# A change to a kernel

A Trainium2 kernel in raw Bass. Each change is traced through the code before it is run; then its result is given, and at the end why.

## The inputs

The reference program's inputs, by name, type and shape:

~~~text
x: float32 [3125, 256]
src: int32 [53125]
dst: int32 [53125]
L0_gnn_W: float32 [256, 256]
L0_gnn_b: float32 [256]
L0_mix_Wqkv: float32 [768, 256]
L0_mix_ln1_g: float32 [256]
L0_mix_ln1_b: float32 [256]
L0_mix_W1: float32 [256, 256]
L0_mix_b1: float32 [256]
L0_mix_W2: float32 [256, 256]
L0_mix_b2: float32 [256]
L0_mix_ln2_g: float32 [256]
L0_mix_ln2_b: float32 [256]
L0_ffn_Wr: float32 [256, 8]
L0_ffn_br: float32 [8]
L0_ffn_ln_g: float32 [8, 256]
L0_ffn_ln_b: float32 [8, 256]
L0_ffn_W1: float32 [8, 256, 1024]
L0_ffn_b1: float32 [8, 1024]
L0_ffn_W2: float32 [8, 1024, 256]
L0_ffn_b2: float32 [8, 256]
~~~

## The kernel

This version passes the check below. Parts that the changes do not touch are left out, as marked.

~~~python
from contextlib import ExitStack
import concourse.bass as bass
from concourse import mybir
ALU = mybir.AluOpType
ACT = mybir.ActivationFunctionType
AX = mybir.AxisListType
F32 = mybir.dt.float32
BF16 = mybir.dt.bfloat16
I32 = mybir.dt.int32
ds = bass.ds
P = 128
class Chain:
    def __init__(self, engine, sem, base=0):
        self.engine, self.sem, self.base, self.n = engine, sem, base, 0
    def link(self, ins):
        ins.then_inc(self.sem, 1)
        self.n += 1
        self.engine.wait_ge(self.sem, self.base + self.n)
    def count(self, ins):
        ins.then_inc(self.sem, 1)
        self.n += 1
def gps_layer(nc, x, src, dst, gnn_w, gnn_b, wqkv_t, ln1_g, ln1_b, w1_t, b1, w2_t, b2, ln2_g, ln2_b,
              wr, br, ffn_g, ffn_b, ffn_w1, ffn_b1, ffn_w2, ffn_b2, out):
    N, D = x.shape
    EDGES = src.shape[0]
    H = 8
    HD = D // H
    E, _, F = ffn_w1.shape
    EPS = 1e-5
    EPS_ATTN = 1e-6
    KC = D // P
    FC = F // P
    NT = -(-N // P)
    TAIL = N - (NT - 1) * P
    NP_ = NT * P
    HALF = NT // 2
    assert NT % 2 == 1 and KC == 2 and TAIL <= 64
    EP = 125
    EC = EDGES // EP
    CH = 85
    NCH = EC // CH
    assert EP * EC == EDGES and CH * NCH == EC
    DBITS = 12
    SC = 512
    PAD_KEY = float(NP_ << DBITS)
    ET = -(-EDGES // P)
    STEPS = ET + NT - 1
    R = 8
    GROUPS = STEPS // R
    assert STEPS % R == 0 and GROUPS > 2 * NT and GROUPS % 2 == 1 and (NP_ << DBITS) < 1 << 24 and NP_ <= 1 << DBITS
    PC = -(-STEPS // P)
    XT = -(-(2 * N) // P) + E - 1
    XT += XT % 2
    SLOTS = XT * P
    with ExitStack() as ctx:
        def sb(name, shape, dt=F32):
            return ctx.enter_context(nc.sbuf_tensor(name, shape, dt))
        def sem(name):
            return ctx.enter_context(nc.semaphore(name))
        def sems(name, n=2):
            return [sem(f"{name}{i}") for i in range(n)]
        y_table = nc.dram_tensor("y_table", [NP_, D], F32, kind="Internal").ap()
        x2_rows = nc.dram_tensor("x2_rows", [NP_, D], F32, kind="Internal").ap()
        path_dram = nc.dram_tensor("path_dram", [1, PC * P], I32, kind="Internal").ap()
        moe_in = nc.dram_tensor("moe_in", [SLOTS, D], F32, kind="Internal").ap()
        moe_out = nc.dram_tensor("moe_out", [SLOTS, D], F32, kind="Internal").ap()
# ... lines 67 to 69 left out
        def carve(arena, at, n, dt=F32):
            v = arena[:, at:at + n]
            return v if dt == F32 else v.bitcast(dt)
        LO_F, HI_F = CH * P // 2, -(-CH * NT // 2)
# ... lines 74 to 85 left out
        exp_q = [carve(arena_a, at + b * D, D) for b in range(2)]; at += 2 * D
        rel_k = [carve(arena_a, at + b * D, D) for b in range(2)]; at += 2 * D
        rel_q = [carve(arena_a, at + b * D, D) for b in range(2)]; at += 2 * D
        VW = P + 4
# ... lines 90 to 104 left out
        H_AT = E * FC * D + E * F - NT * D
# ... lines 106 to 115 left out
        for _ in range(4):
# ... lines 117 to 142 left out
        SETS = 5
# ... lines 144 to 158 left out
        mv = sb("mv", [P, NT, 2])
        rstd = sb("rstd", [P, NT])
        nw_v = sb("nw_v", [P, NT])
        nw_i = sb("nw_i", [P, NT], I32)
        nw_a = sb("nw_a", [P, NT])
# ... lines 164 to 166 left out
        stats_flat = stats[:, :, :].rearrange("p t six -> p (t six)")
        mv_flat = mv[:, :, :].rearrange("p t two -> p (t two)")
        kvbd = sb("kvbd", [P, KC, VW])
        zden = sb("zden", [P, 2, H])
        g1_col = sb("g1_col", [P, KC])
        o1_col = sb("o1_col", [P, KC])
        b1_col = sb("b1_col", [P, KC])
        wr_sb = sb("wr_sb", [P, KC, E])
        br_r = sb("br_r", [P, E])
        eg_col = sb("eg_col", [P, E * KC])
        eb_col = sb("eb_col", [P, E * KC])
        NE = NT * E
        logit = sb("logit", [P, NE])
        prob = sb("prob", [P, NE])
        hot1 = sb("hot1", [P, NE])
        hot2 = sb("hot2", [P, NE])
        rt_a = sb("rt_a", [P, NE])
        rt_b = sb("rt_b", [P, NE])
        rank_w = sb("rank_w", [P, NE])
        valid = sb("valid", [P, NE])
        c_m = sb("c_m", [P, NT])
        shift = slot_f = sb("slot_f", [P, NT])
        c_s = sb("c_s", [P, NT])
        p_1 = sb("p_1", [P, NT])
        p_2 = sb("p_2", [P, NT])
        wt_1 = sb("wt_1", [P, NT])
        wt_2 = sb("wt_2", [P, NT])
        slot_1 = sb("slot_1", [P, NT], I32)
        slot_2 = sb("slot_2", [P, NT], I32)
        e_f = sb("e_f", [P, E])
        e_cum = sb("e_cum", [P, E])
        e_base = sb("e_base", [P, E])
        e_i = sb("e_i", [P, E], I32)
        xt_iota = carve(arena_w, 6144, XT * E)[0:1]
        xt_cmp = carve(arena_w, 6144 + XT * E, XT * E)[0:1]
        xt_f = sb("xt_f", [1, XT])
        expert_of = sb("expert_of", [1, XT + 2], I32)
        const_end = sb("const_end", [1, 2])
        ps = ctx.enter_context(nc.psum_tensor("ps", [P, 8, 512], F32))
        s_edges = sem("s_edges"); s_x = sem("s_x"); s_wts = sem("s_wts"); s_reps = sem("s_reps")
        s_const = sem("s_const"); s_pool = sem("s_pool"); s_hzero = sem("s_hzero")
        s_dve0 = sem("s_dve0")
        oh_ready = sems("oh_ready"); oh_used = sems("oh_used"); s_deg = sem("s_deg")
        s_ln = sem("s_ln"); s_dinv = sem("s_dinv"); s_y = sem("s_y"); s_ytab = sem("s_ytab")
        s_sort = sem("s_sort"); s_turned = sem("s_turned")
        s_path = sem("s_path"); s_last = sem("s_last"); s_tiles = sem("s_tiles"); s_pdram = sem("s_pdram")
        s_prow = sem("s_prow")
        m_tp = sems("m_tp"); m_nT = sems("m_nT"); m_qkv = sems("m_qkv"); m_exp = sems("m_exp")
        m_phi = sems("m_phi"); m_kv = sems("m_kv"); s_vone = sem("s_vone"); s_bd = sem("s_bd")
        a_num = sems("a_num"); a_x1 = sems("a_x1"); a_tp = sems("a_tp"); a_x1T = sems("a_x1T")
        a_h = sems("a_h"); a_hT = sems("a_hT"); a_y = sems("a_y"); a_out = sems("a_out")
        s_tile = sem("s_tile"); s_xn = sem("s_xn"); s_means = sem("s_means"); a_s = sems("a_s")
        idx_ready = sem("idx_ready"); gathered = sems("gathered", 2 * R)
        hot_ready = sem("hot_ready"); summed = sem("summed"); added = sem("added")
        c_sc = sems("c_sc"); c_tp = sems("c_tp"); c_T = sems("c_T"); c_mm = sems("c_mm")
        c_x = sems("c_x"); c_n = sem("c_n"); c_fifth = sem("c_fifth"); c_w = sem("c_w"); c_x2 = sems("c_x2"); c_x2o = sems("c_x2o")
        c_xt = sems("c_xt"); c_tp2 = sems("c_tp2"); c_T2 = sems("c_T2"); c_lg = sems("c_lg")
        c_lc = sems("c_lc")
        s_zero = sem("s_zero"); s_small = sem("s_small"); s_moe0 = sem("s_moe0"); s_bias = sem("s_bias")
        in_place = sems("in_place")
        s_route = sem("s_route"); s_exp = sem("s_exp")
        s_cnt = sem("s_cnt"); s_rank = sem("s_rank"); s_slot = sem("s_slot"); s_etab = sem("s_etab")
        s_scat = sem("s_scat"); s_w1 = sem("s_w1"); s_w2 = sem("s_w2")
        x_in = sems("x_in"); x_tp = sems("x_tp"); x_T = sems("x_T"); x_h = sems("x_h", 4)
        x_g = sems("x_g", 4); x_w1 = sems("x_w1"); x_y = sems("x_y"); x_yb = sems("x_yb"); x_out = sems("x_out")
        f_x = sems("f_x", SETS); f_y = sem("f_y"); f_out = sems("f_out", SETS)
        f_1, f_2 = gathered[0:SETS], gathered[R:R + SETS]
        F1_BASE, F2_BASE = 16 * (GROUPS - GROUPS // 2), 16 * (GROUPS // 2)
        def rep(v, n):
            return v.rearrange("(a n) -> a n", a=1).broadcast_to([P, n])
        def bank(k):
            return ps[:, k, :]
        PH_ROWS = 8
        turns = []
        def node_tiles(engine, body):
            body(0, 0, 0, False)
            body(0, 1, 1, False)
            with engine.Fori(1, HALF) as i:
                body(i, 0, i * 2, False)
                body(i, 1, i * 2 + 1, False)
            body(HALF, 0, NT - 1, True)
        def staggered(engine, front, back, peel=False):
            def turn(i, tail=False):
                front(i, 1, i * 2 + 1, False)
                back(i, 0, i * 2, False)
                front(i + 1, 0, i * 2 + 2, tail)
                back(i, 1, i * 2 + 1, False)
            front(0, 0, 0, False)
            turn(0)
            with engine.Fori(1, HALF - 1 if peel else HALF) as i:
                turn(i)
            if peel:
                turn(HALF - 1, True)
            back(HALF, 0, NT - 1, True)
        def repeat(engine, n, body):
            body(0)
            with engine.Fori(1, n) as i:
                body(i)
        def step_sum(u):
            return ps[:, 4 + u // 2, (u % 2) * D:(u % 2 + 1) * D]
        def i_is_late(t):
            return not (isinstance(t, int) and t == 0)
        block = ctx.enter_context(nc.Block())
        @block.vector
        def _(dve):
            V = nc.vector
            ch = Chain(dve, s_dve0)
            def inv_sqrt(c, dst, var, eps):
                c.link(V.tensor_scalar(nw_v[:, :], var, eps, None, ALU.add))
                c.link(V.tensor_single_scalar(nw_i[:, :], nw_v[:, :].bitcast(I32), 1, ALU.logical_shift_right))
                c.link(V.tensor_scalar(dst[:, :].bitcast(I32), nw_i[:, :], -1.0, float(0x5F3759DF), ALU.mult, ALU.add))
                for _ in range(4):
                    c.link(V.tensor_tensor(nw_a[:, :], dst[:, :], dst[:, :], ALU.mult))
                    c.link(V.tensor_tensor(nw_a[:, :], nw_a[:, :], nw_v[:, :], ALU.mult))
                    c.link(V.tensor_scalar(nw_a[:, :], nw_a[:, :], -0.5, 1.5, ALU.mult, ALU.add))
                    c.link(V.tensor_tensor(dst[:, :], dst[:, :], nw_a[:, :], ALU.mult))
            V.memset(rows_s[0], PAD_KEY).then_inc(s_sort, 1)
            V.memset(kvbd[:, :, :], 0.0).then_inc(s_bd, 1)
            dve.wait_ge(s_edges, 32)
            dve.wait_ge(s_sort, 1)
            V.scalar_tensor_tensor(out=rows_s[0][0:EP, 0:EC], in0=src_i[0:EP, :], scalar=float(1 << DBITS),
                                   in1=dst_e[0:EP, :], op0=ALU.mult, op1=ALU.add).then_inc(s_sort, 1)
            n_sort = [2]
            cur = [0, 0]
            def settle():
                dve.wait_ge(s_sort, n_sort[0])
            def exchange(which, dist):
                a = (rows_s, cols_s)[which]
                s = a[cur[which]].rearrange("p (a two d) -> p a two d", two=2, d=dist)
                o = a[1 - cur[which]].rearrange("p (a two d) -> p a two d", two=2, d=dist)
                V.tensor_tensor(o[:, :, 0, :], s[:, :, 0, :], s[:, :, 1, :], ALU.min).then_inc(s_sort, 1)
                V.tensor_tensor(o[:, :, 1, :], s[:, :, 0, :], s[:, :, 1, :], ALU.max).then_inc(s_sort, 1)
                n_sort[0] += 2
                settle()
                cur[which] = 1 - cur[which]
            def negate(view):
                V.tensor_scalar(view, view, -1.0, None, ALU.mult).then_inc(s_sort, 1)
                n_sort[0] += 1
                settle()
# ... lines 306 to 319 left out
            def half_view(a, h):
                return a.rearrange("p (a two h) -> p a two h", two=2, h=h)[:, :, 1, :]
            def mid_view(a, h):
                return a.rearrange("p (a q h) -> p a q h", q=4, h=h)[:, :, 1:3, :]
# ... lines 324 to 357 left out
            V.scalar_tensor_tensor(out=shift[:, :], in0=mv[:, :, 0], scalar=-1.0, in1=rstd[:, :],
                                   op0=ALU.mult, op1=ALU.mult).then_inc(s_means, 1)
            dve.wait_ge(s_deg, 1)
            ch.link(V.tensor_copy(deg[:, :], bank(7)[:, 0:NT]))
            ch.link(V.tensor_scalar(has[:, :], deg[:, :], 0.0, None, ALU.is_gt))
            ch.link(V.tensor_scalar(deg[:, :], deg[:, :], 1.0, None, ALU.max))
            inv_sqrt(ch, deg, deg[:, :], 0.0)
            V.tensor_tensor(dinv[:, :], deg[:, :], has[:, :], ALU.mult).then_inc(s_dinv, 1)
            turn(True)
            negate(half_view(cols_s[0], 4))
# ... lines 368 to 392 left out
            V.tensor_copy(tile_i[:, :], tile_f[:, :]).then_inc(s_tiles, 1)
            dve.wait_ge(m_kv[0], HALF + 1)
            dve.wait_ge(m_kv[1], HALF)
            dve.wait_ge(s_bd, 1)
            for c in range(KC):
# ... lines 398 to 402 left out
            def group_at(g):
                dve.reg_load(tiles, path[0:1, ds(g * R, R)])
                at_tile = [dve.snap(r, min_val=0, max_val=ET - 1) for r in tiles]
                at_block = [nc.s_assert_within(
                    dve.snap(g * R + u - at_tile[u]), 0, NT - 1,
                    skip_runtime_bounds_check_because="a step moves either the tile or the block on")
                            for u in range(R)]
                return at_tile, at_block
            def make_hots(g, half):
                at_tile, at_block = group_at(g)
                for u in range(R):
                    V.tensor_scalar(hot_of[half][u], iota[:, 0:P], block_at[:, ds(at_block[u], 1)],
                                    src_f[:, ds(at_tile[u], 1)], ALU.add, ALU.is_equal).then_inc(hot_ready, 1)
            def sum_rows(g):
                at_block = group_at(g)[1]
                for u in range(R):
                    if u == 0:
                        dve.wait_ge(summed, g * R + R)
                    if u > 1 or i_is_late(g):
                        dve.wait_ge(added, g * R + (u - 1))
                    block_h = (h_all, h_odd)[u % 2][:, ds(at_block[u] * D, D)]
                    V.tensor_tensor(block_h, block_h, step_sum(u), ALU.add).then_inc(added, 1)
            def moments(c, rows, t):
                c.count(V.bn_stats(stats_flat[:, ds(t * 6, 6)], rows))
            def keep(out_, in_):
                return V.tensor_scalar(out_, in_, 1.0, None, ALU.mult)
            def means(c):
                dve.wait_ge(s_tile, c.base)
                for t in range(NT):
                    last = V.bn_aggr(mv[:, t, :], stats[:, t, :])
                c.link(last)
                inv_sqrt(c, rstd, mv[:, :, 1], EPS)
            def normed(out_, in_, t):
                return V.tensor_scalar(out_, in_, mv_flat[:, ds(t * 2, 1)], rstd[:, ds(t, 1)],
                                       ALU.subtract, ALU.mult)
            def tile_of(a, t):
                return a[:, ds(t * D, D)]
            per = 5
            base = [0]
            def pass2(i, b, t, tail):
                if i_is_late(t):
                    sum_rows(t - 1)
# ... lines 445 to 477 left out
            base_x1 = base[0]
            def ffn_front(i, b, t, tail):
                dve.wait_ge(a_tp[b], i)
                normed(work[b][1], tile_of(xn_all, t), t).then_inc(a_x1[b], 1)
            def ffn_back(i, b, t, tail):
                sum_rows(t + (NT - 1))
                c = Chain(dve, s_tile, base_x1 + t * 2)
                w2 = work[b][2]
                dve.wait_ge(a_y[b], i + 1)
                c.link(V.tensor_tensor(w2, bank(2 + b)[:, 0:D], b2_r, ALU.add))
                keep(tile_of(xn_all, t), w2).then_inc(a_out[b], 1)
                moments(c, w2, t)
                make_hots(t + (NT + 1), b)
# ... lines 491 to 501 left out
            base_x2 = base[0]
            def combine_front(i, b, t, tail):
                normed(work[b][2], tile_of(xn_all, t), t).then_inc(c_n, 1)
            def combine_back(i, b, t, tail):
                c = Chain(dve, s_tile, base_x2 + t * 3)
                w0, w1, w2 = work[b]
                dve.wait_ge(c_fifth, t + 1)
                dve.wait_ge(c_x[b], i * 16 + 16)
                c.link(V.tensor_tensor(w0, w0, bank(4 + b)[:, 0:D], ALU.max))
                c.link(V.tensor_tensor(w0, w0, rows_g[b], ALU.add))
                dve.wait_ge(c_w, t + 1)
                dve.wait_ge(c_x2o[b], 16 * i)
                V.tensor_tensor(w1, w0, w2, ALU.add).then_inc(c_x2[b], 1)
                dve.wait_ge(c_x2[b], i + 1)
                keep(tile_of(h_all, t), w1)
                moments(c, w1, t)
            staggered(dve, combine_front, combine_back)
            base[0] += NT * 3
            c = Chain(dve, s_tile, base[0])
            means(c)
            base[0] += c.n
            base_xt = base[0]
            def route_front(i, b, t, tail):
                c = Chain(dve, s_tile, base_xt + t)
                w2 = work[b][2]
                dve.wait_ge(c_tp2[b], i)
                normed(w2, tile_of(h_all, t), t).then_inc(c_xt[b], 1)
                dve.wait_ge(c_xt[b], i + 1)
                keep(tile_of(h_all, t), w2)
                moments(c, w2, t)
            def route_back(i, b, t, tail):
                dve.wait_ge(c_lg[b], i + 1)
                V.tensor_tensor(logit[:, ds(t * E, E)], bank(6 + b)[:, 0:E], br_r[:, :],
                                ALU.add).then_inc(c_lc[b], 1)
            dve.wait_ge(s_small, 7 * 16)
            staggered(dve, route_front, route_back)
            base[0] += NT
            c = Chain(dve, s_tile, base[0])
            means(c)
            base[0] += c.n
            V.scalar_tensor_tensor(out=shift[:, :], in0=mv[:, :, 0], scalar=-1.0, in1=rstd[:, :],
                                   op0=ALU.mult, op1=ALU.mult).then_inc(s_means, 1)
            def te(a):
                return a.rearrange("p (t e) -> p t e", e=E)
            def over_e(a):
                return a[:, :].unsqueeze(2).broadcast_to([P, NT, E])
            def over_t(a):
                return a[:, :].unsqueeze(1).broadcast_to([P, NT, E])
            dve.wait_ge(c_lc[0], HALF + 1)
            dve.wait_ge(c_lc[1], HALF)
            ch.link(V.tensor_reduce(c_m[:, :], te(logit[:, :]), AX.X, ALU.max))
            V.tensor_tensor(te(logit[:, :]), te(logit[:, :]), over_e(c_m), ALU.subtract).then_inc(s_route, 1)
            dve.wait_ge(s_exp, 1)
            ch.link(V.tensor_reduce(c_s[:, :], te(prob[:, :]), AX.X, ALU.add))
            ch.link(V.reciprocal(c_s[:, :], c_s[:, :]))
            ch.link(V.tensor_tensor(te(prob[:, :]), te(prob[:, :]), over_e(c_s), ALU.mult))
            dve.wait_ge(s_const, 3)
            for p_k, hot in ((p_1, hot1), (p_2, hot2)):
                ch.link(V.tensor_reduce(p_k[:, :], te(prob[:, :]), AX.X, ALU.max))
                ch.link(V.tensor_tensor(te(rt_a[:, :]), te(prob[:, :]), over_e(p_k), ALU.is_equal))
                ch.link(V.tensor_tensor(rt_a[:, :], rt_a[:, :], rank_w[:, :], ALU.mult))
                ch.link(V.tensor_reduce(c_m[:, :], te(rt_a[:, :]), AX.X, ALU.max))
                ch.link(V.tensor_tensor(te(hot[:, :]), te(rt_a[:, :]), over_e(c_m), ALU.is_equal))
                if hot is hot1:
                    ch.link(V.scalar_tensor_tensor(out=prob[:, :], in0=hot[:, :], scalar=-2.0, in1=prob[:, :],
                                                   op0=ALU.mult, op1=ALU.add))
            ch.link(V.tensor_tensor(c_s[:, :], p_1[:, :], p_2[:, :], ALU.add))
            ch.link(V.reciprocal(c_s[:, :], c_s[:, :]))
            ch.link(V.tensor_tensor(wt_1[:, :], p_1[:, :], c_s[:, :], ALU.mult))
            ch.link(V.tensor_tensor(wt_2[:, :], p_2[:, :], c_s[:, :], ALU.mult))
            ch.link(V.tensor_tensor(rt_b[:, :], hot1[:, :], hot2[:, :], ALU.add))
            V.tensor_tensor(rt_b[:, :], rt_b[:, :], valid[:, :], ALU.mult).then_inc(s_cnt, 1)
            dve.wait_ge(s_rank, 1)
            ch.link(V.tensor_copy(rt_b[:, :], bank(1)[:, 0:NE]))
            for e in range(E):
                last = V.tensor_tensor_scan(te(rt_a[:, :])[:, :, e], ones_m[:, 0:NT], te(rt_b[:, :])[:, :, e],
                                            0.0, ALU.mult, ALU.add)
            ch.link(last)
            ch.link(V.tensor_copy(e_f[:, :], te(rt_a[:, :])[:, NT - 1, :]))
            ch.link(V.tensor_tensor(rt_a[:, :], rt_a[:, :], rt_b[:, :], ALU.subtract))
            ch.link(V.tensor_scalar(e_f[:, :], e_f[:, :], float(P - 1), None, ALU.add))
# ... lines 583 to 590 left out
            for hot, slot in ((hot1, slot_1), (hot2, slot_2)):
                ch.link(V.tensor_tensor(rt_b[:, :], hot[:, :], rt_a[:, :], ALU.mult))
                ch.link(V.tensor_reduce(slot_f[:, :], te(rt_b[:, :]), AX.X, ALU.add))
                V.tensor_copy(slot[:, :], slot_f[:, :]).then_inc(s_slot, 1)
                dve.wait_ge(s_slot, 1 if hot is hot1 else 2)
            ch.link(V.tensor_tensor(xt_cmp[:, :].rearrange("p (k e) -> p k e", e=E),
# ... lines 597 to 606 left out
            def copy_w1(e, b, i):
                dve.wait_ge(x_h[2 * b + 1], i)
                keep(w1_now[b], w1_all[:, ds(e * (KC * F), KC * F)]).then_inc(x_w1[b], 1)
            def evac_x(e, b, i):
                dve.wait_ge(x_tp[b], i + 1)
                for k in range(KC):
                    V.tensor_scalar(xeT[b][:, k * P:(k + 1) * P], bank(4)[:, k * P:(k + 1) * P],
                                    eg_col[:, ds(e * KC + k, 1)], eb_col[:, ds(e * KC + k, 1)],
                                    ALU.mult, ALU.add).then_inc(x_T[b], 1)
            def bias_y(e, b, i):
                dve.wait_ge(x_y[b], i + 1)
                dve.wait_ge(x_out[b], 16 * i)
                V.tensor_tensor(yt[b], bank(6 + b)[:, 0:D], b2_all[:, ds(e * D, D)], ALU.add).then_inc(x_yb[b], 1)
            def experts(regs, at):
                dve.reg_load(regs, expert_of[0:1, ds(at, len(regs))])
                return [dve.snap(r, min_val=0, max_val=E - 1) for r in regs]
# ... lines 623 to 626 left out
            def expert_tiles(i):
                es = experts(er, i * 2)
                for b in range(2):
                    copy_w1(es[2 + b], b, i + 1)
                    evac_x(es[2 + b], b, i + 1)
                    bias_y(es[b], b, i)
# ... lines 633 to 637 left out
            for t in range(NT):
# ... lines 639 to 642 left out
                V.scalar_tensor_tensor(out=fin_x[b][0:n], in0=fin_1[b][0:n], scalar=wt_1[0:n, t:t + 1],
                                       in1=fin_x[b][0:n], op0=ALU.mult, op1=ALU.add).then_inc(s_tile, 1)
                dve.wait_ge(s_tile, base_fin + t + 1)
                dve.wait_ge(f_2[b], F2_BASE + 16 * (i + 1))
                V.scalar_tensor_tensor(out=fin_x[b][0:n], in0=fin_2[b][0:n], scalar=wt_2[0:n, t:t + 1],
                                       in1=fin_x[b][0:n], op0=ALU.mult, op1=ALU.add).then_inc(f_y, 1)
        @block.tensor
        def _(pe):
            T = nc.tensor
# ... lines 652 to 661 left out
            def turn2(dst, rows, signal):
                for k in range(KC):
                    last = T.transpose(dst[:, k * P:(k + 1) * P], rows(k), ident[:, :])
                last.then_inc(signal, 1)
            def wkv(k, o, n):
                return wqkv_sb[:, k * 3 * D + o:k * 3 * D + o + n]
            def pass1_turn(t):
                i, b = t // 2, t % 2
                pe.wait_ge(in_place[b], i + 1)
                if t:
                    pe.wait_ge(m_nT[1 - b], i + b)
                turn2(bank(1), lambda k: work[b][0][:, k * P:(k + 1) * P], m_tp[b])
# ... lines 674 to 686 left out
            def pass1_back(t):
                i, b = t // 2, t % 2
                pe.wait_ge(m_phi[b], (i + 1) * 2)
                pe.wait_ge(m_exp[b], (i + 1) * 5)
                n = TAIL if t == NT - 1 else P
                for c in range(KC):
                    last = T.matmul(bank(6 + c)[:, 0:P + 1], rel_k[b][0:n, c * P:(c + 1) * P],
                                    v_ext[b][0:n, c * VW:c * VW + P + 1], start=False, stop=(t == NT - 1),
                                    skip_group_check=True)
                last.then_inc(m_kv[b], 1)
            fronts = [0]
            def pass1(n):
                for t in range(fronts[0], min(fronts[0] + n, NT)):
                    if t == 0:
                        pass1_turn(0)
                    if t + 1 < NT:
                        pass1_turn(t + 1)
                    pass1_front(t)
                    if t:
                        pass1_back(t - 1)
                    fronts[0] = t + 1
# ... lines 708 to 710 left out
            pe.wait_ge(s_vone, 2)
            for c in range(KC):
                T.matmul(bank(6 + c)[:, 0:P + 1], zero_w[:, 0:P], zero_w[:, 0:P + 1], start=True, stop=False,
                         skip_group_check=True)
            for k, (to_cols, live, count) in enumerate(turns):
                pe.wait_ge(s_sort, count)
                for c in range(4):
                    if to_cols:
                        blk = rows_s[live][:, c * P:(c + 1) * P]
                    else:
                        blk = cols_s[live].rearrange("q (p c) -> q c p", c=4)[:, c, :]
                    last = T.transpose(bank(0)[:, c * P:(c + 1) * P], blk, ident[:, :])
                last.then_inc(s_turned, 1)
                if k:
                    pass1(1 if to_cols else 2)
            pass1(NT)
            pe.wait_ge(s_path, 1)
            T.matmul(bank(0)[:, 0:ET - 1], last_m[:, :], end_f[:, 0:ET - 1], start=True,
                     stop=True).then_inc(s_last, 1)
            pass1_back(NT - 1)
            pe.wait_ge(s_reps, 4 * 16)
            def edge_steps(turn, half):
                g = turn * 2 + half
                for u in range(R):
                    pe.wait_ge(gathered[half * R + u], 16 * (turn + 1))
                    pe.wait_ge(hot_ready, g * R + u + 1)
                    if u % 2 == 0 and i_is_late(g):
                        pe.wait_ge(added, g * R + (u + 2 - R))
                    T.matmul(step_sum(u), hot_of[half][u], rows_of[half][u], start=True,
                             stop=True).then_inc(summed, 1)
            pe.wait_ge(s_bd, 1 + 8 * KC)
            def pass2(i, b, t, tail):
                pe.wait_ge(in_place[b], i + 1 + (HALF + 1 - b))
                pe.wait_ge(a_s[b], i)
                for c in range(KC):
                    last = T.matmul(bank(b)[:, c * VW:(c + 1) * VW], exp_q[b][:, c * P:(c + 1) * P],
                                    kvbd[:, c, :], start=True, stop=True)
                last.then_inc(a_num[b], 1)
                edge_steps(i, b)
            node_tiles(pe, pass2)
            def ffn_front(i, b, t, tail):
                pe.wait_ge(a_x1[b], i + 1)
                pe.wait_ge(a_x1T[1 - b], 2 * i + 2 * b)
                turn2(bank(0), lambda k: work[b][1][:, k * P:(k + 1) * P], a_tp[b])
                pe.wait_ge(a_x1T[b], 2 * (i + 1))
                pe.wait_ge(a_hT[1 - b], 2 * i + 2 * b)
                for o in range(KC):
                    for k in range(KC):
                        last = T.matmul(bank(1)[:, o * P:(o + 1) * P], w1_sb[:, k * D + o * P:k * D + (o + 1) * P],
                                        nT[b][:, k * P:(k + 1) * P], start=(k == 0), stop=(k == KC - 1))
                last.then_inc(a_h[b], 1)
            def ffn_back(i, b, t, tail):
                pe.wait_ge(a_hT[b], 2 * (i + 1))
                pe.wait_ge(a_out[b], i)
                for k in range(KC):
                    last = T.matmul(bank(2 + b)[:, 0:D], exp_k[b][:, k * P:(k + 1) * P],
                                    w2_sb[:, k * D:(k + 1) * D], start=(k == 0), stop=(k == KC - 1))
                    if k == 0:
                        for o in range(KC):
                            T.matmul(bank(2 + b)[:, o * P:(o + 1) * P], nT[b][:, o * P:(o + 1) * P],
                                     ident[:, :], start=False, stop=False)
                last.then_inc(a_y[b], 1)
                edge_steps(i + (HALF + b), 1 - b)
            staggered(pe, ffn_front, ffn_back)
            with pe.Fori(NT, (GROUPS - 1) // 2) as i:
                edge_steps(i, 0)
                edge_steps(i, 1)
            edge_steps(GROUPS // 2, 0)
            def combine_front(i, b, t, tail):
                pe.wait_ge(c_sc[b], 2 * (i + 1))
                pe.wait_ge(c_T[b], i)
                for k in range(KC):
                    for h in (exp_k[b], exp_q[b]):
                        last = T.matmul(bank(b)[:, k * P:(k + 1) * P], h[:, k * P:(k + 1) * P], ident[:, :],
                                        start=(h is exp_k[b]), stop=(h is exp_q[b]))
                last.then_inc(c_tp[b], 1)
            def combine_back(i, b, t, tail):
                pe.wait_ge(c_T[b], i + 1)
                pe.wait_ge(c_x2[b], i)
                T.matmul(bank(4 + b)[:, 0:D], ones_m[0:1, :], gb_r[0:1, :], start=True, stop=False)
                for k in range(KC):
                    last = T.matmul(bank(4 + b)[:, 0:D], nT[b][:, k * P:(k + 1) * P],
                                    gw_sb[:, k * D:(k + 1) * D], start=False, stop=(k == KC - 1))
                last.then_inc(c_mm[b], 1)
            def route_front(i, b, t, tail):
                pe.wait_ge(c_xt[b], i + 1)
                pe.wait_ge(c_T2[b], i)
                turn2(bank(2 + b), lambda k: work[b][2][:, k * P:(k + 1) * P], c_tp2[b])
            def route_back(i, b, t, tail):
                pe.wait_ge(c_T2[b], i + 1)
                pe.wait_ge(c_lc[b], i)
                for k in range(KC):
                    last = T.matmul(bank(6 + b)[:, 0:E], exp_q[b][:, k * P:(k + 1) * P], wr_sb[:, k, :],
                                    start=(k == 0), stop=(k == KC - 1))
                last.then_inc(c_lg[b], 1)
            pe.wait_ge(added, STEPS)
            staggered(pe, combine_front, combine_back)
            pe.wait_ge(s_small, 7 * 16)
            staggered(pe, route_front, route_back)
            pe.wait_ge(s_cnt, 1)
            T.matmul(bank(0)[:, 0:NE], below[:, :], rt_b[:, :], start=True, stop=True)
            T.matmul(bank(1)[:, 0:NE], ones_m[:, :], rt_b[:, :], start=True, stop=True).then_inc(s_rank, 1)
            pe.wait_ge(s_slot, 2)
            pe.wait_ge(s_etab, 2)
            er = [pe.alloc_register(f"pe_expert{n}") for n in range(2)]
            def turn_x(b, i, seen):
                pe.wait_ge(x_in[b], 16 * (i + 1))
                pe.wait_ge(x_T[1 - b], 2 * seen)
                turn2(bank(4), lambda k: xd[b][:, k * P:(k + 1) * P], x_tp[b])
            def first(b, i):
                pe.wait_ge(x_T[b], 2 * (i + 1))
                pe.wait_ge(x_w1[b], i + 1)
                for s in range(2):
                    pe.wait_ge(x_g[2 * b + s], 4 * i)
                    for f in range(4):
                        for k in range(KC):
                            at = k * F + (4 * s + f) * P
                            last = T.matmul(bank(2 * b + s)[:, f * P:(f + 1) * P], w1_now[b][:, at:at + P],
                                            xeT[b][:, k * P:(k + 1) * P], start=(k == 0), stop=(k == KC - 1))
                    last.then_inc(x_h[2 * b + s], 1)
            def second(e, b, i):
                pe.wait_ge(x_yb[b], i)
                for k in range(FC):
                    if k % 4 == 0:
                        pe.wait_ge(x_g[2 * b + k // 4], 4 * (i + 1))
                    last = T.matmul(bank(6 + b)[:, 0:D], hidT[b][:, k * P:(k + 1) * P],
                                    w2_all[:, ds(e * (FC * D) + k * D, D)], start=(k == 0), stop=(k == FC - 1))
                last.then_inc(x_y[b], 1)
            def experts(regs, at):
                pe.reg_load(regs, expert_of[0:1, ds(at, len(regs))])
                return [pe.snap(r, min_val=0, max_val=E - 1) for r in regs]
# ... lines 842 to 845 left out
            def expert_tiles(i):
                ea, eb = experts(er, i * 2)
                first(1, i)
                turn_x(0, i + 1, i + 1)
                second(ea, 0, i)
                first(0, i + 1)
                turn_x(1, i + 1, i + 2)
                second(eb, 1, i)
# ... lines 854 to 860 left out
        def _(act):
            A = nc.scalar
            act.wait_ge(s_means, 1)
            for t in range(NT):
                xt = xn_all[:, t * D:(t + 1) * D]
                last = A.activation(xt, xt, ACT.Identity, bias=shift[:, t:t + 1], scale=rstd[:, t:t + 1])
            last.then_inc(s_ln, 1)
            act.wait_ge(s_ln, 1)
            def pass1_front(i, b, t, tail):
                act.wait_ge(m_tp[b], i)
                A.activation(work[b][0], xn_all[:, ds(t * D, D)], ACT.Copy).then_inc(in_place[b], 1)
                A.activation(y_all[:, ds(t * D, D)], xn_all[:, ds(t * D, D)], ACT.Copy,
                             scale=dinv[:, ds(t, 1)]).then_inc(s_y, 1)
                act.wait_ge(m_tp[b], i + 1)
                act.wait_ge(m_qkv[b], i)
                A.activation(nT[b], bank(1)[:, 0:D], ACT.Copy).then_inc(m_nT[b], 1)
            def pass1_back(i, b, t, tail):
                act.wait_ge(m_qkv[b], i + 1)
                act.wait_ge(m_phi[b], 2 * i)
                act.wait_ge(m_kv[b], i)
                A.activation(exp_k[b], bank(2 + b)[:, 0:D], ACT.Exp).then_inc(m_exp[b], 1)
                A.activation(rel_k[b], bank(2 + b)[:, 0:D], ACT.Relu).then_inc(m_exp[b], 1)
                A.activation(exp_q[b], bank(4 + b)[:, 0:D], ACT.Exp).then_inc(m_exp[b], 1)
                A.activation(rel_q[b], bank(4 + b)[:, 0:D], ACT.Relu).then_inc(m_exp[b], 1)
                A.activation(v_ext[b].rearrange("p (c v) -> p c v", c=KC)[:, :, 0:P],
                             bank(2 + b)[:, D:2 * D].rearrange("p (c v) -> p c v", c=KC),
                             ACT.Copy).then_inc(m_exp[b], 1)
# ... lines 888 to 892 left out
            def indices(turn, half):
                g = turn * 2 + half
                act.reg_load(tiles, path[0:1, ds(g * R, R)])
                for u in range(R):
                    t = act.snap(tiles[u], min_val=0, max_val=ET - 1)
                    if i_is_late(turn):
                        act.wait_ge(gathered[half * R + u], 16 * turn)
                    A.activation(idx_g[:, half * R + u:half * R + u + 1], dst_i[:, ds(t, 1)],
                                 ACT.Copy).then_inc(idx_ready, 1)
            indices(0, 0)
            def pass2(i, b, t, tail):
                act.wait_ge(a_num[b], i)
                act.wait_ge(m_phi[b], 2 * (HALF + (1 - b)))
                A.activation(exp_q[b], qT_all[:, ds(t * D, D)], ACT.Copy).then_inc(in_place[b], 1)
                indices(i + b, 1 - b)
            node_tiles(act, pass2)
            def ffn(i, b, t, tail):
                act.wait_ge(a_tp[b], i + 1)
                act.wait_ge(a_y[b], i)
                for k in range(KC):
                    A.activation(nT[b][:, k * P:(k + 1) * P], bank(0)[:, k * P:(k + 1) * P], ACT.Identity,
                                 bias=o1_col[:, k:k + 1], scale=g1_col[:, k:k + 1]).then_inc(a_x1T[b], 1)
                act.wait_ge(a_h[b], i + 1)
                for o in range(KC):
                    A.activation(exp_k[b][:, o * P:(o + 1) * P], bank(1)[:, o * P:(o + 1) * P], ACT.Gelu,
                                 bias=b1_col[:, o:o + 1]).then_inc(a_hT[b], 1)
                indices(i + (HALF + 1), b)
            act.wait_ge(s_small, 7 * 16)
            node_tiles(act, ffn)
            for g in range(2 * NT + 1, GROUPS):
                indices(g // 2, g % 2)
            act.wait_ge(added, STEPS)
            def combine_front(i, b, t, tail):
                act.wait_ge(c_tp[b], i)
                for h, to in ((h_all, exp_k[b]), (h_odd, exp_q[b])):
                    A.activation(to, h[:, ds(t * D, D)], ACT.Copy, scale=dinv[:, ds(t, 1)]).then_inc(c_sc[b], 1)
            def fifth(b, count):
                act.wait_ge(c_mm[b], count)
                A.activation(work[b][0], bank(4 + b)[:, 0:D], ACT.Copy, scale=0.2).then_inc(c_fifth, 1)
            def combine_back(i, b, t, tail):
                act.wait_ge(c_tp[b], i + 1)
                A.activation(nT[b], bank(b)[:, 0:D], ACT.Copy).then_inc(c_T[b], 1)
                if i_is_late(t):
                    fifth(1 - b, i + b)
            def route_in(i, b, t, tail):
                act.wait_ge(c_tp2[b], i + 1)
                act.wait_ge(c_lg[b], i)
                A.activation(exp_q[b], bank(2 + b)[:, 0:D], ACT.Copy).then_inc(c_T2[b], 1)
            staggered(act, combine_front, combine_back)
            fifth(0, HALF + 1)
            node_tiles(act, route_in)
            act.wait_ge(s_means, 2)
            for t in range(NT):
                h = h_all[:, t * D:(t + 1) * D]
                A.activation(h, h, ACT.Identity, bias=shift[:, t:t + 1], scale=rstd[:, t:t + 1]).then_inc(s_xn, 1)
            act.wait_ge(s_route, 1)
            A.activation(prob[:, :], logit[:, :], ACT.Exp).then_inc(s_exp, 1)
            act.wait_ge(s_etab, 2)
            act.wait_ge(s_bias, 32)
            er = [act.alloc_register(f"act_expert{n}") for n in range(2)]
            def gelu(e, b, i):
                act.wait_ge(x_y[b], i)
                for s in range(2):
                    act.wait_ge(x_h[2 * b + s], i + 1)
                    for f in range(4):
                        c = 4 * s + f
                        A.activation(hidT[b][:, c * P:(c + 1) * P], bank(2 * b + s)[:, f * P:(f + 1) * P],
                                     ACT.Gelu, bias=b1_all[:, ds(e * FC + c, 1)]).then_inc(x_g[2 * b + s], 1)
            def expert_tiles(i):
                act.reg_load(er, expert_of[0:1, ds(i * 2, 2)])
                for b in range(2):
                    gelu(act.snap(er[b], min_val=0, max_val=E - 1), b, i)
            repeat(act, XT // 2, expert_tiles)
        @block.gpsimd
        def _(pool):
            G = nc.gpsimd
            ch = Chain(pool, s_pool)
            G.memset(xn_all[:, (NT - 1) * D:NT * D], 0.0).then_inc(s_hzero, 1)
            G.memset(zero_w, 0.0).then_inc(s_zero, 1)
# ... lines 972 to 1003 left out
            for t in range(NT):
# ... lines 1005 to 1007 left out
                pool.wait_ge(m_exp[b], i * 5 + 3)
                G.tensor_scalar(exp_q[b], exp_q[b], 1.0, None, ALU.min).then_inc(s_pool, 1)
                pool.wait_ge(s_pool, ch.n + 1)
                G.tensor_tensor(rel_k[b], exp_k[b], rel_k[b], ALU.add).then_inc(m_phi[b], 1)
                pool.wait_ge(m_exp[b], i * 5 + 4)
                pool.wait_ge(s_pool, ch.n + 2)
                G.tensor_tensor(qT_all[:, t * D:(t + 1) * D], exp_q[b], rel_q[b], ALU.add).then_inc(m_phi[b], 1)
                ch.n += 2
            pool.wait_ge(s_ytab, 32)
# ... lines 1017 to 1023 left out
            def gathers(turn, half):
                g = turn * 2 + half
                for u in range(R):
                    pool.wait_ge(idx_ready, g * R + u + 1)
                    if i_is_late(turn):
                        pool.wait_ge(summed, g * R + (u + 1 - 2 * R))
                    pool.reg_add(bound, zero_reg, NP_ - 1)
                    at = half * R + u
                    G.indirect_dma_start(out=rows_of[half][u], out_offset=None, in_=y_table,
                                         in_offset=bass.IndirectOffsetOnAxis(ap=idx_g[:, at:at + 1], axis=0),
                                         bounds_check=bound, oob_is_err=True).then_inc(gathered[at], 16)
            def two_groups(i):
                gathers(i, 0)
                gathers(i, 1)
            repeat(pool, GROUPS // 2, two_groups)
            gathers(GROUPS // 2, 0)
            def combine(i, b, t, tail):
                w2 = work[b][2]
                pool.wait_ge(c_n, t + 1)
                G.tensor_tensor(w2, w2, ln2g_r, ALU.mult).then_inc(s_pool, 1)
                pool.wait_ge(s_pool, t + (ch.n + 1))
                G.tensor_tensor(w2, w2, ln2b_r, ALU.add).then_inc(c_w, 1)
            node_tiles(pool, combine)
            pool.wait_ge(s_slot, 2)
            pool.wait_ge(s_xn, NT)
            for t in range(NT):
                n = TAIL if t == NT - 1 else P
# ... lines 1051 to 1068 left out
        def _(sp):
# ... lines 1070 to 1081 left out
            with nc.allow_non_contiguous_dma(reason="a few columns"):
                sp.dma_start(g1_col[:, :], ln1_g.rearrange("(k p) -> p k", p=P)).then_inc(s_small, 16)
                sp.dma_start(o1_col[:, :], ln1_b.rearrange("(k p) -> p k", p=P)).then_inc(s_small, 16)
                sp.dma_start(b1_col[:, :], b1.rearrange("(k p) -> p k", p=P)).then_inc(s_small, 16)
                sp.dma_start(eg_col[:, :], ffn_g.rearrange("e (k p) -> p (e k)", p=P)).then_inc(s_small, 16)
                sp.dma_start(eb_col[:, :], ffn_b.rearrange("e (k p) -> p (e k)", p=P)).then_inc(s_small, 16)
            sp.dma_start(wr_sb[:, :, :], wr.rearrange("(k p) e -> p k e", p=P)).then_inc(s_small, 16)
            sp.dma_start(br_r[:, :], rep(br, E)).then_inc(s_small, 16)
            sp.wait_ge(s_zero, 1)
            sp.dma_start(moe_in.rearrange("(p s) d -> p s d", p=P),
                         zero_w.unsqueeze(1).broadcast_to([P, XT, D])).then_inc(s_moe0, 16)
            for t0, t1 in ((0, 2 * NT // 3), (2 * NT // 3, NT)):
                sp.wait_ge(s_y, t1)
# ... lines 1095 to 1098 left out
                sp.dma_start(path_dram.rearrange("a (c p) -> p (a c)", p=P), tile_i[:, :]).then_inc(s_pdram, 16)
            sp.wait_ge(s_pdram, 16)
            sp.dma_start(path[:, :], path_dram).then_inc(s_prow, 16)
            def load_x(i, b, t, tail):
                n = TAIL if tail else P
                sp.wait_ge(c_x2[b], i)
                sp.dma_start(rows_g[b][0:n], x[ds(t * P, n), :]).then_inc(c_x[b], 16)
            def store_x2(i, b, t, tail):
                sp.wait_ge(c_x2[b], i + 1)
                sp.dma_start(x2_rows[ds(t * P, P), :], work[b][1]).then_inc(c_x2o[b], 16)
            sp.wait_ge(added, STEPS)
            staggered(sp, load_x, store_x2, peel=True)
            sp.wait_ge(c_n, NT)
            sp.dma_start(w2_all.rearrange("p (e k d) -> p e k d", e=E, k=FC),
                         ffn_w2.rearrange("e (k p) d -> p e k d", p=P)).then_inc(s_w2, 16)
            sp.wait_ge(c_lc[0], HALF + 1)
            sp.wait_ge(c_lc[1], HALF)
            sp.dma_start(w1_all.rearrange("p (e k f) -> p e k f", e=E, k=KC),
                         ffn_w1.rearrange("e (k p) f -> p e k f", p=P)).then_inc(s_w1, 16)
            sp.wait_ge(c_x2o[0], 16 * (HALF + 1))
            sp.wait_ge(c_x2o[1], 16 * HALF)
            sp.dma_start(b2_all, ffn_b2.rearrange("(a e) d -> a (e d)", a=1).broadcast_to([P, E * D])).then_inc(s_bias, 16)
            with nc.allow_non_contiguous_dma(reason="a few columns"):
                sp.dma_start(b1_all, ffn_b1.rearrange("e (k p) -> p (e k)", p=P)).then_inc(s_bias, 16)
            sp.wait_ge(s_scat, 2 * NT * 16)
            def load_xd(b, i):
                sp.wait_ge(x_tp[b], i)
                sp.dma_start(xd[b], moe_in[ds((i * 2 + b) * P, P), :]).then_inc(x_in[b], 16)
            def store_y(b, i):
                sp.wait_ge(x_yb[b], i + 1)
                sp.dma_start(moe_out[ds((i * 2 + b) * P, P), :], yt[b]).then_inc(x_out[b], 16)
            load_xd(0, 0)
            load_xd(1, 0)
            load_xd(0, 1)
            def expert_tiles(i):
                load_xd(1, i + 1)
                store_y(0, i)
                load_xd(0, i + 2)
                store_y(1, i)
# ... lines 1138 to 1146 left out
            def load_f(t):
                n = TAIL if t == NT - 1 else P
                b, i = t % SETS, t // SETS
                if i:
                    sp.wait_ge(f_out[b], 16 * i)
                sp.dma_start(fin_x[b][0:n], x2_rows[t * P:t * P + n, :]).then_inc(f_x[b], 16)
            AHEAD = SETS - 2
# ... lines 1154 to 1164 left out
_INS = ["x", "src", "dst", "L0_gnn_W", "L0_gnn_b", "L0_mix_Wqkv", "L0_mix_ln1_g", "L0_mix_ln1_b", "L0_mix_W1",
        "L0_mix_b1", "L0_mix_W2", "L0_mix_b2", "L0_mix_ln2_g", "L0_mix_ln2_b", "L0_ffn_Wr", "L0_ffn_br",
        "L0_ffn_ln_g", "L0_ffn_ln_b", "L0_ffn_W1", "L0_ffn_b1", "L0_ffn_W2", "L0_ffn_b2"]
_TRANSPOSED = {"L0_mix_Wqkv", "L0_mix_W1", "L0_mix_W2"}
def kernel(**inputs):
# ... lines 1170 to 1175 left out
    for name in _INS:
# ... lines 1177 to 1179 left out
        args.append(nc.dram_tensor(f"in_{name}", a.shape, _mybir.dt.from_np(a.dtype), kind="ExternalInput").ap())
    out = nc.dram_tensor("out_x", inputs["x"].shape, _mybir.dt.float32, kind="ExternalOutput").ap()
# ... lines 1182 to 1185 left out
~~~

## The check

Each version is built for the chip and then run in the instruction-level simulator with its race detector on. The run must end, and the outputs must be finite and agree with the reference within bounds. A version can fail by a data race, a semaphore race, a deadlock, NaN or inf, wrong values, a read of memory that it has not written, or a refusal by the build. The simulator fills memory that was never written with NaN and refuses most reads of bytes that still belong to an earlier tile. The race detector takes semaphore waits and drains, with what follows from them, as order. Queue order serves between TensorE's matmuls and transposes, except in the row-tile case below; on another engine it does not order a compute instruction's write after an earlier compute instruction's read, whatever the distance. It also counts as data races, when nothing orders them, two engines on one PSUM bank and 32-partition quadrant, reads included; two matmuls from different row tiles of one tiling mode into one bank and quadrant; and two Pool instructions in which different Q7 cores both read or both write the same 16 partitions, the cores being counted from each operand's start partition. A wait on an engine's compute instruction covers its earlier compute instructions. Most reads of SBUF or PSUM bytes last written under another tensor's name are refused, padding included.

## Change 1, to the kernel above

~~~diff
--- before.py
+++ after.py
@@ -220,8 +220,8 @@
         hot_ready = sem("hot_ready"); summed = sem("summed"); added = sem("added")
         c_sc = sems("c_sc"); c_tp = sems("c_tp"); c_T = sems("c_T"); c_mm = sems("c_mm")
         c_x = sems("c_x"); c_n = sem("c_n"); c_fifth = sem("c_fifth"); c_w = sem("c_w"); c_x2 = sems("c_x2"); c_x2o = sems("c_x2o")
-        c_xt = sems("c_xt"); c_tp2 = sems("c_tp2"); c_T2 = sems("c_T2"); c_lg = sems("c_lg")
-        c_lc = sems("c_lc")
+        c_xt = sems("c_xt"); c_tp2 = sems("c_tp2"); c_T2 = sems("c_T2"); c_lg = sem("c_lg")
+        c_lc = sem("c_lc")
         s_zero = sem("s_zero"); s_small = sem("s_small"); s_moe0 = sem("s_moe0"); s_bias = sem("s_bias")
         in_place = sems("in_place")
         s_route = sem("s_route"); s_exp = sem("s_exp")
@@ -275,7 +275,7 @@
                 c.link(V.tensor_scalar(nw_v[:, :], var, eps, None, ALU.add))
                 c.link(V.tensor_single_scalar(nw_i[:, :], nw_v[:, :].bitcast(I32), 1, ALU.logical_shift_right))
                 c.link(V.tensor_scalar(dst[:, :].bitcast(I32), nw_i[:, :], -1.0, float(0x5F3759DF), ALU.mult, ALU.add))
-                for _ in range(4):
+                for _ in range(3):
                     c.link(V.tensor_tensor(nw_a[:, :], dst[:, :], dst[:, :], ALU.mult))
                     c.link(V.tensor_tensor(nw_a[:, :], nw_a[:, :], nw_v[:, :], ALU.mult))
                     c.link(V.tensor_scalar(nw_a[:, :], nw_a[:, :], -0.5, 1.5, ALU.mult, ALU.add))
@@ -521,7 +521,7 @@
             means(c)
             base[0] += c.n
             base_xt = base[0]
-            def route_front(i, b, t, tail):
+            def route_in(i, b, t, tail):
                 c = Chain(dve, s_tile, base_xt + t)
                 w2 = work[b][2]
                 dve.wait_ge(c_tp2[b], i)
@@ -529,28 +529,26 @@
                 dve.wait_ge(c_xt[b], i + 1)
                 keep(tile_of(h_all, t), w2)
                 moments(c, w2, t)
-            def route_back(i, b, t, tail):
-                dve.wait_ge(c_lg[b], i + 1)
-                V.tensor_tensor(logit[:, ds(t * E, E)], bank(6 + b)[:, 0:E], br_r[:, :],
-                                ALU.add).then_inc(c_lc[b], 1)
-            dve.wait_ge(s_small, 7 * 16)
-            staggered(dve, route_front, route_back)
+            node_tiles(dve, route_in)
             base[0] += NT
-            c = Chain(dve, s_tile, base[0])
-            means(c)
-            base[0] += c.n
-            V.scalar_tensor_tensor(out=shift[:, :], in0=mv[:, :, 0], scalar=-1.0, in1=rstd[:, :],
-                                   op0=ALU.mult, op1=ALU.mult).then_inc(s_means, 1)
             def te(a):
                 return a.rearrange("p (t e) -> p t e", e=E)
             def over_e(a):
                 return a[:, :].unsqueeze(2).broadcast_to([P, NT, E])
             def over_t(a):
                 return a[:, :].unsqueeze(1).broadcast_to([P, NT, E])
-            dve.wait_ge(c_lc[0], HALF + 1)
-            dve.wait_ge(c_lc[1], HALF)
+            dve.wait_ge(s_small, 7 * 16)
+            dve.wait_ge(c_lg, NT)
+            V.tensor_tensor(te(logit[:, :]), te(bank(6)[:, 0:NE]),
+                            br_r[:, :].unsqueeze(1).broadcast_to([P, NT, E]), ALU.add).then_inc(c_lc, 1)
+            dve.wait_ge(c_lc, 1)
             ch.link(V.tensor_reduce(c_m[:, :], te(logit[:, :]), AX.X, ALU.max))
             V.tensor_tensor(te(logit[:, :]), te(logit[:, :]), over_e(c_m), ALU.subtract).then_inc(s_route, 1)
+            c = Chain(dve, s_tile, base[0])
+            means(c)
+            base[0] += c.n
+            V.scalar_tensor_tensor(out=shift[:, :], in0=mv[:, :, 0], scalar=-1.0, in1=rstd[:, :],
+                                   op0=ALU.mult, op1=ALU.mult).then_inc(s_means, 1)
             dve.wait_ge(s_exp, 1)
             ch.link(V.tensor_reduce(c_s[:, :], te(prob[:, :]), AX.X, ALU.add))
             ch.link(V.reciprocal(c_s[:, :], c_s[:, :]))
@@ -723,10 +721,10 @@
                 last.then_inc(s_turned, 1)
                 if k:
                     pass1(1 if to_cols else 2)
-            pass1(NT)
             pe.wait_ge(s_path, 1)
             T.matmul(bank(0)[:, 0:ET - 1], last_m[:, :], end_f[:, 0:ET - 1], start=True,
                      stop=True).then_inc(s_last, 1)
+            pass1(NT)
             pass1_back(NT - 1)
             pe.wait_ge(s_reps, 4 * 16)
             def edge_steps(turn, half):
@@ -798,11 +796,10 @@
                 turn2(bank(2 + b), lambda k: work[b][2][:, k * P:(k + 1) * P], c_tp2[b])
             def route_back(i, b, t, tail):
                 pe.wait_ge(c_T2[b], i + 1)
-                pe.wait_ge(c_lc[b], i)
                 for k in range(KC):
-                    last = T.matmul(bank(6 + b)[:, 0:E], exp_q[b][:, k * P:(k + 1) * P], wr_sb[:, k, :],
+                    last = T.matmul(bank(6)[:, ds(t * E, E)], exp_q[b][:, k * P:(k + 1) * P], wr_sb[:, k, :],
                                     start=(k == 0), stop=(k == KC - 1))
-                last.then_inc(c_lg[b], 1)
+                last.then_inc(c_lg, 1)
             pe.wait_ge(added, STEPS)
             staggered(pe, combine_front, combine_back)
             pe.wait_ge(s_small, 7 * 16)
@@ -936,17 +933,18 @@
                     fifth(1 - b, i + b)
             def route_in(i, b, t, tail):
                 act.wait_ge(c_tp2[b], i + 1)
-                act.wait_ge(c_lg[b], i)
+                if i_is_late(i):
+                    act.wait_ge(c_lg, t - 1)
                 A.activation(exp_q[b], bank(2 + b)[:, 0:D], ACT.Copy).then_inc(c_T2[b], 1)
             staggered(act, combine_front, combine_back)
             fifth(0, HALF + 1)
             node_tiles(act, route_in)
+            act.wait_ge(s_route, 1)
+            A.activation(prob[:, :], logit[:, :], ACT.Exp).then_inc(s_exp, 1)
             act.wait_ge(s_means, 2)
             for t in range(NT):
                 h = h_all[:, t * D:(t + 1) * D]
                 A.activation(h, h, ACT.Identity, bias=shift[:, t:t + 1], scale=rstd[:, t:t + 1]).then_inc(s_xn, 1)
-            act.wait_ge(s_route, 1)
-            A.activation(prob[:, :], logit[:, :], ACT.Exp).then_inc(s_exp, 1)
             act.wait_ge(s_etab, 2)
             act.wait_ge(s_bias, 32)
             er = [act.alloc_register(f"act_expert{n}") for n in range(2)]
@@ -1111,8 +1109,7 @@
             sp.wait_ge(c_n, NT)
             sp.dma_start(w2_all.rearrange("p (e k d) -> p e k d", e=E, k=FC),
                          ffn_w2.rearrange("e (k p) d -> p e k d", p=P)).then_inc(s_w2, 16)
-            sp.wait_ge(c_lc[0], HALF + 1)
-            sp.wait_ge(c_lc[1], HALF)
+            sp.wait_ge(c_lg, NT)
             sp.dma_start(w1_all.rearrange("p (e k f) -> p e k f", e=E, k=KC),
                          ffn_w1.rearrange("e (k p) f -> p e k f", p=P)).then_inc(s_w1, 16)
             sp.wait_ge(c_x2o[0], 16 * (HALF + 1))
~~~

### Trace

1. Hunks in order.
 - `c_lg` and `c_lc` become single semaphores.
 - `inv_sqrt` drops from 4 to 3 refinement rounds.
 - The DVE route loop becomes `route_in` under `node_tiles`. `route_back`, with its waits on `c_lg[b]`, is gone. One `tensor_tensor` over `bank(6)[:, 0:NE]` writes `logit`, and `means` moves after the `s_route` signal.
 - On PE, `pass1(NT)` moves behind the `s_last` matmul.
 - PE `route_back` writes `bank(6)[:, ds(t * E, E)]` and no longer waits on `c_lc`.
 - ACT `route_in` waits `c_lg` at `t - 1`, and the Exp moves before the `s_means` wait.
 - SP starts the `w1_all` load on `c_lg >= NT` instead of on both `c_lc` counts.

2. Newton rounds. The magic start is off by about 3.4 percent. One round leaves about 1.7e-3, two about 5e-6, and three reach fp32 rounding. Chains count by `c.n` and `base[0] += c.n`, so a shorter link list shifts all bases together. Values hold.

3. PSUM bank 6. Does a later `start=True` destroy an earlier tile's logits? By the Trainium skill's PSUM page, `first_mm` clears bits over the bank, not data. Tile t issues k=0 with start and k=1 right after, before any other group in bank 6, so no group is open when the next one clears. Tiles use disjoint columns `t*E..t*E+E`. NE fits a bank, since the unchanged `bank(1)[:, 0:NE]` matmul already needs that. The DVE read waits `c_lg >= NT`, so PE and DVE do not meet in the bank. Bank 6 is next written by `second`, behind `pe.wait_ge(s_cnt, 1)`, which comes after the DVE read.

4. ACT overwriting `exp_q[b]`. Trips: t=0 and t=1 have i=0, an int, so no wait. At t=2, `c_lg >= 1` means tile 0's matmuls are done. At t=3 it is 2, which covers tile 1. At t=NT-1, i=HALF counts as late and the wait is NT-2, covering tile NT-3, the last user of `exp_q[0]`. Only PE increments, in order, so no two increments compete for one value. For t=0 and 1, `combine_back` on ACT has already waited `c_tp[b]` through the last combine read.

5. Cycle among the route loops? PE order is front 0, front 1, back 0, front 2, back 1. Front 2 needs `c_T2[0] >= 1`, from ACT tile 0, and `c_xt[0] >= 2`, from DVE tile 2, which needs `c_tp2[0] >= 1` from front 0. ACT tile 2 needs `c_lg >= 1` from back 0, issued before front 2. In the middle, ACT tile t needs back t-2, which PE issues before front t. At the end, back NT-1 needs only ACT tile NT-1. No cycle appears.

6. DVE reuse of `work[b][2]`. Normed at t writes bytes that `keep` and `moments` of t-2 read. At t-1 the DVE waits `c_xt[1-b]` on a normed that follows those reads, and a wait covers the engine's earlier instructions. PE's transpose read is covered by `c_tp2[b] >= i`. This holds through t=NT-1.

7. New DVE block. The logits add has one PSUM input and one SBUF broadcast, which is legal. `br_r` is covered by `s_small` at 7*16, and `c_lc >= 1` precedes the reduce. ACT waits `s_route` and then `s_means >= 2`; DVE signals `s_route`, runs `means`, signals `s_means`, then waits `s_exp`. The orders agree. `means` waits `s_tile` at its base, so the last `moments` is in before `bn_aggr`. ACT's rewrite of `h_all` waits on `s_means`, behind the keeps.

8. PE move. `wait_ge(s_path, 1)` now precedes the remaining pass-1 tiles. The DVE's visible waits on `m_kv` come after `tile_i`, so the path appears not to need them. The lines that signal `s_path`, and `pass1_front`, are left out. The printed pass-1 code writes bank 1 and banks 6 and 7, and ACT reads its results in banks 2 to 5; bank 0 is next reused in `pass2`, behind `s_bd`. No fault is visible.

9. SP waits. What did the old `c_lc[0] >= HALF + 1` cover? The last DVE `route_back` followed `route_front(NT-1)` in program order, so it covered that tile's `keep(tile_of(h_all, t), w2)` and `moments(c, w2, t)`, both reading `work[0][2]`. What does `c_lg >= NT` cover? It follows from PE's last matmul, ACT's `c_T2`, PE's `c_tp2`, and DVE's `c_xt` on normed NT-1. That reaches the normed and everything before it, but not the `keep` and `moments` issued after it. PE consumes `w2` without waiting for those two.

10. Does a following load land on `work[0][2]`? After `w1_all` the SP waits `c_x2o`, which protects the DMA's reads of `work[b][1]`, and then loads `b2_all` and `b1_all`. That wait at that place may mean that these loads overlay the `work` buffers, while `w1_all`, issued earlier, does not touch `work[b][1]`. `b2_all` is E*D columns wide, E tiles of D, and `work[0][2]` plausibly adjoins `work[0][1]`. The lines that carve `work` and `b2_all` (in 117 to 142) are left out, so the overlap is inferred. `c_x2o` belongs to combine and brings no order for route instructions, and nothing else stands between SP and these loads.

11. Does anything else order them? `c_x2o[0] >= 16 * (HALF + 1)` follows from `c_x2`, signalled before the route loop. `s_scat`, which would cover the DVE, is waited on only after the `b2_all` load. So, if the overlay holds, a DMA write is unordered against two DVE reads for tile NT-1. Timing would nearly always favour the DVE, but the detector counts order, not time.

12. Weighing. Numerics, the bank-6 layout, the `exp_q` handoff and loop progress all close. The one thing lost is the coverage of the last tile's DVE reads by SP's wait, which most likely shows as a data race between the SP expert-constant load and `bn_stats` or `keep` on `work[0][2]`. It depends on an unprinted overlay, so the forecast leans to a data race without certainty.

Verdict before the run: it fails with a data race (chance of passing: 39 in 100).

### Result

The version failed with a data race.

~~~text
RaceCondition: Single-core race (core 0)
WRITE(slot_f) without proper synchronization with prior op READ(slot_f) which is Activation instruction #917, but this WRITE is only synchronized with Activation instructions through #916.
Prior Instruction I-9374 : ACT Activation wait:S[s_means]>=2 out=[dt.float32@arena_b_set+18176:[[24576, 128], [1, 256]]] in=[dt.float32@arena_b_set+18176:[[24576, 128], [1, 256]], dt.float32@slot_f_set:[[25, 128], [1, 1]], dt.float32@rstd_set:[[25, 128], [1, 1]], 0] func=ActivationFunctionType.Identity  update:S[s_xn]++1
Current Instruction I-5070 : DVE TensorReduce wait:S[s_dve0]>=87 out=[dt.float32@slot_f_set:[[25, 128], [1, 25]]] in=[dt.float32@rt_b_set:[[200, 128], [8, 25], [1, 8]]] op=AluOpType.add axis=AxisListType.X  update:S[s_dve0]++1
~~~

## Trying a fix

`shift` and `slot_f` are one tensor. ACT instruction #917 reads it as the bias of the first `h_all` normalization; the DVE `tensor_reduce` into `slot_f` is ordered only behind #916, the Exp. Before the change that Exp followed all `NT` normalizations, so `s_exp` covered their reads. Moving the Exp ahead of `act.wait_ge(s_means, 2)` removed that cover. The repair must order every normalization before the first reduce; `s_xn` at `NT` counts exactly those. A wait there keeps the early Exp and needs no space, unlike a separate tensor. The same slip, cover lost by a moved signal, stands in SP: `c_lg` misses the DVE's last `keep` and `moments`. `b2_all` likely reuses `work`, so `c_lc` is awaited before it.

~~~diff
--- before.py
+++ after.py
@@ -587,4 +587,5 @@
             ch.link(V.tensor_tensor(rt_a[:, :], rt_a[:, :], bank(0)[:, 0:NE], ALU.add))
             ch.link(V.tensor_tensor(te(rt_a[:, :]), te(rt_a[:, :]), over_t(e_base), ALU.add))
+            dve.wait_ge(s_xn, NT)
             for hot, slot in ((hot1, slot_1), (hot2, slot_2)):
                 ch.link(V.tensor_tensor(rt_b[:, :], hot[:, :], rt_a[:, :], ALU.mult))
@@ -1113,4 +1114,5 @@
             sp.dma_start(w1_all.rearrange("p (e k f) -> p e k f", e=E, k=KC),
                          ffn_w1.rearrange("e (k p) f -> p e k f", p=P)).then_inc(s_w1, 16)
+            sp.wait_ge(c_lc, 1)
             sp.wait_ge(c_x2o[0], 16 * (HALF + 1))
             sp.wait_ge(c_x2o[1], 16 * HALF)
~~~

The DVE now reaches the `slot_f` reduce only after all `NT` ACT reads. ACT needs `s_means` at 2, signalled earlier by the DVE, so no cycle arises. `c_lc` reaches 1 without any later SP work, so SP cannot stall on it. No space or chain count changes. Left-out lines between `s_exp` and the slot loop, or a `w1_all` overlay on `work`, could hide another race; a pass is nevertheless more likely. Chance of passing: 77 in 100.

The patched version passed the check.

The run confirms that the patched version passes the check; it was not run on a chip. `dve.wait_ge(s_xn, NT)` cures the reported fault and keeps the early Exp. The `c_lc` wait, from a guess at left-out lines, holds the `b2_all` and `b1_all` loads until the logits add is done. "Cover lost by a moved signal" is wrong for SP: its wait itself was changed, from `c_lc` to `c_lg`.

## Why change 1 failed

The deciding rule is the check's: a wait on an engine's compute instruction covers its earlier compute instructions, and none issued after it. `dve.wait_ge(s_exp, 1)` therefore protects only what ACT issues up to the Exp.

The waits on `s_rank` and `s_dve0` that follow on the DVE do not wait on ACT's Identity loop, which now stands behind the Exp.

A run on the chip could give wrong values: the Trainium skill's architecture page says engines run independently and unsynced access to one memory is a real hazard. A late Identity could take slot numbers as bias; not run.

The trace in hindsight. The forecast of a data race was right. The cause was wrong: steps 9 to 12 expected it at the SP expert-constant load and `work[0][2]`, on an overlay inferred from left-out lines.

Step 7 was the deciding miss: "The orders agree" compared signal order and never asked what `s_exp` still covered. The alias `shift = slot_f` was printed.

Step 12, "The one thing lost is the coverage of the last tile's DVE reads", is false: the cover of ACT's `shift` reads by `s_exp` was lost too.

No run reported a race on `work[0][2]`. The patched version also waits on `c_lc` before `b2_all`, so its pass does not settle the step 10 doubt, and the overlay remains unprinted. Bank 6, the `exp_q` handoff, the PE move and three Newton rounds, judged sound in the trace, pass with it in the simulator.

To carry over. When a change moves a signalling instruction ahead of others on its engine, list what the waits on that signal used to cover, and look for two names of one buffer, such as `shift` and `slot_f`, among the reads that fall out.
